# A change to a kernel

A Trainium2 kernel in raw Bass. Each change is traced through the code before it is run; then its result is given, and at the end why.

## The inputs

From the reference program:

~~~python
kernel_name = 'mk_adaln_d1_jaxref_r8_2db6c0'
_drawn_inputs = setup_inputs
def setup_inputs(seed: int=0):
    np.random.seed(seed)
    _w = jnp.asarray
    def _L0_attn_setup():
        import jax, jax.numpy as jnp
        import numpy as np
        BH = 32
        BW = 32
        key = jax.random.key(seed)
        k1, k2, k3, k4 = jax.random.split(key, 4)
        B, S, K, N = (2, 256, 512, 512)
        data = jax.random.normal(k1, (B, S, K), dtype=jnp.float32)
        weight = jax.random.normal(k2, (N, K), dtype=jnp.float32) * 0.02
        bias = jax.random.normal(k3, (N,), dtype=jnp.float32) * 0.02
        Nb, Kb = (N // BH, K // BW)
        block_on = jax.random.uniform(k4, (Nb, Kb)) < 0.3
        mask = jnp.repeat(jnp.repeat(block_on, BH, axis=0), BW, axis=1).astype(jnp.int32)
        return {'data': data, 'mask': mask, 'weight': weight, 'bias': bias}
    _L0_attn_in = _L0_attn_setup()
    def _L0_ffn_setup():
        import jax, jax.numpy as jnp
        import numpy as np
        DIM = 512
        HID = 1376
        R = 16
        SCALING = 32.0 / 16.0
        def _lora_linear(x, w, a, b):
            base = jnp.einsum('bsd,od->bso', x, w)
            low = jnp.einsum('bsr,or->bso', jnp.einsum('bsd,rd->bsr', x, a), b)
            return base + low * SCALING
        key = jax.random.key(seed)
        ks = jax.random.split(key, 10)
        s_in = 1.0 / np.sqrt(DIM)
        s_hid = 1.0 / np.sqrt(HID)
        return {'x': jax.random.normal(ks[0], (4, 256, DIM), jnp.float32), 'w1': jax.random.normal(ks[1], (HID, DIM), jnp.float32) * s_in, 'w3': jax.random.normal(ks[2], (HID, DIM), jnp.float32) * s_in, 'w2': jax.random.normal(ks[3], (DIM, HID), jnp.float32) * s_hid, 'lora_A1': jax.random.normal(ks[4], (R, DIM), jnp.float32) * s_in, 'lora_B1': jax.random.normal(ks[5], (HID, R), jnp.float32) * 0.02, 'lora_A3': jax.random.normal(ks[6], (R, DIM), jnp.float32) * s_in, 'lora_B3': jax.random.normal(ks[7], (HID, R), jnp.float32) * 0.02, 'lora_A2': jax.random.normal(ks[8], (R, HID), jnp.float32) * s_hid, 'lora_B2': jax.random.normal(ks[9], (DIM, R), jnp.float32) * 0.02}
    _L0_ffn_in = _L0_ffn_setup()
    _L0_c = _w((lambda *s: np.random.randn(*s).astype(np.float32) * 0.05)(2, 512))
    _L0_wmod = _w((lambda *s: np.random.randn(*s).astype(np.float32) * 0.05)(512, 6 * 512) * 512 ** (-0.5))
    _d = {'L0_attn_data': _L0_attn_in['data'], 'L0_attn_mask': _L0_attn_in['mask'], 'L0_attn_weight': _L0_attn_in['weight'], 'L0_attn_bias': _L0_attn_in['bias'], 'L0_ffn_w1': _L0_ffn_in['w1'], 'L0_ffn_w3': _L0_ffn_in['w3'], 'L0_ffn_w2': _L0_ffn_in['w2'], 'L0_ffn_lora_A1': _L0_ffn_in['lora_A1'], 'L0_ffn_lora_B1': _L0_ffn_in['lora_B1'], 'L0_ffn_lora_A3': _L0_ffn_in['lora_A3'], 'L0_ffn_lora_B3': _L0_ffn_in['lora_B3'], 'L0_ffn_lora_A2': _L0_ffn_in['lora_A2'], 'L0_ffn_lora_B2': _L0_ffn_in['lora_B2'], 'L0_c': _L0_c, 'L0_wmod': _L0_wmod}
    _x0 = _d['L0_attn_data']
    _d['L0_attn_data'] = jax.random.normal(jax.random.fold_in(jax.random.key(seed), 1), (2, 512, 512), dtype=_x0.dtype)
    del _x0
    return _d
def setup_inputs(seed=0):
    import zlib
    import numpy as np
    out = dict(_drawn_inputs(seed))
    spreads = {}
    factors = {'L0_attn_bias': 8.0}
    for name, (base, spread) in spreads.items():
        noise = np.random.default_rng([zlib.crc32(name.encode()), seed]).standard_normal(out[name].shape)
        drawn = base * np.exp(spread * noise) if base else spread * noise
        out[name] = jnp.asarray(drawn.astype(out[name].dtype))
    for name, factor in factors.items():
        out[name] = (out[name] * factor).astype(out[name].dtype)
    return out
~~~

## The kernel

This version passes the check below. Parts that the changes do not touch are left out, as marked.

~~~python
from contextlib import ExitStack
import numpy as np
import concourse.bass as bass
from concourse import mybir
P = 128
ALU = mybir.AluOpType
ACT = mybir.ActivationFunctionType
AX = mybir.AxisListType
F32 = mybir.dt.float32
F32R = mybir.dt.float32r
I32 = mybir.dt.int32
B, S, D, HID, R = 2, 512, 512, 1376, 16
BLOCK = 32
SCALING = 32.0 / 16.0
EPS = 1e-05
GATE_MIN = 0.25
KT = D // P
T = S // P
TILES = B * T
NORMS = 2 * TILES
HT = -(-HID // P)
WIDTH = [min(P, HID - j * P) for j in range(HT)]
NB = D // BLOCK
HALF = D // 2
SLOTS = 4
EARLY_TILES = 2
WARM_MATMULS = 28
RANKS = 4 * R
QUAD = 32
SHIFT_A, SCALE_A, GATE_A, SHIFT_F, SCALE_F, GATE_F = range(6)
A2_COLS = -(-HT // 2) * P
LORA_B2, LORA_B13 = 0, 2 * D
LORA_A13 = LORA_B13 + HID
LORA_A2 = LORA_A13 + D
LORA_COLS = LORA_A2 + A2_COLS
LORA_FIRST, LORA_EARLY = 2, 4
LORA_CUTS = [(LORA_B13, LORA_B13 + 3 * P), (LORA_A13, LORA_A2), (LORA_A2, LORA_A2 + P), (LORA_B2, LORA_B13),
             (LORA_B13 + 3 * P, LORA_A13), (LORA_A2 + P, LORA_COLS)]
LORA_A = (1, 2, 5)
BLOCK_ONES, KEEP_B, KEEP_A = 0, P, P + 1
HALF_ON = P + 2
KEEP_BIAS = P + 4
IDENT = P + 6
MOD_C = IDENT + P
CONST_COLS = MOD_C + B * KT
PASSES = [(0, 0), (1, 0), (0, 1), (1, 1)]
CHUNKS = 12
LOW_DVE = (8, 9, 10, 11)
WHOLE_DVE = (4, 5, 6, 7, 9, 11)
X1_POOL = (4, 5, 6, 7)
TURN_BANKS = (1, 0, 2, 3)
GATE_COPIES = T
CENTRED = {0: 2, 1: 2, 4: 4, 5: 4, 6: 6, 8: 8, 9: 8, 10: 10}
NORMS_ACT = (2, 5, 8)
NORMS_DVE = (2, 3, 4)
X2_POOL = (0, 1, 2)
STEP_TURN = {3: 0, 4: 1, 5: 2, 6: 3}
MERGES = [("merge", r) for r in range(3 * HT)]
FIRST_MERGES = 2
FILL_H = 2
def side_jobs():
    jobs = [MERGES[2]]
    for s in range(HT):
        jobs += MERGES[3 * (s + 1):3 * (s + 2)]
        if s in STEP_TURN:
            jobs.append(("turn", STEP_TURN[s]))
    return jobs
SIDE_JOBS = side_jobs()
SIDE = {job: n for n, job in enumerate(SIDE_JOBS)}
def build(nc, x, mask, weight, bias, ffn, lora, wmod, consts, out):
    x_rows = x.rearrange("(b p t) d -> b p t d", b=B, p=P)
    out_rows = out.rearrange("b (p t) d -> b p t d", p=P)
    wmod_rows = wmod.rearrange("(k p) n -> p k n", p=P)
    with ExitStack() as ctx:
        def sb(name, shape, dt=F32, at=ctx):
            return at.enter_context(nc.sbuf_tensor(name, shape, dt))
        def sem(name):
            return ctx.enter_context(nc.semaphore(name))
        xt = sb("xt", [P, B, T, D])
        ht_hi = [sb(f"ht_hi{b}", [P, KT, S], F32R) for b in range(B)]
        ht_lo = [sb(f"ht_lo{b}", [P, KT, S], F32R) for b in range(B)]
# ... lines 82 to 98 left out
        def weight_tiles(js, at):
            for j in js:
                up_hi.append(sb(f"w13_hi{j}", [P, KT, 2, WIDTH[j]], F32R, at))
                up_lo.append(sb(f"w13_lo{j}", [P, KT, 2, WIDTH[j]], F32R, at))
                down_hi.append(sb(f"w2_hi{j}", [P, D], F32R, at))
                down_lo.append(sb(f"w2_lo{j}", [P, D], F32R, at))
# ... lines 105 to 130 left out
        acc = [ctx.enter_context(nc.psum_tensor(f"acc{t}", [P, D], F32)) for t in range(T)]
        up_a = ctx.enter_context(nc.psum_tensor("up_a", [P, S], F32))
        up_b = ctx.enter_context(nc.psum_tensor("up_b", [P, S], F32))
        side = [ctx.enter_context(nc.psum_tensor(f"side{n}", [P, 512], F32)) for n in range(2)]
# ... lines 135 to 156 left out
        mask_out = sem("mask_out")
# ... lines 158 to 161 left out
        mod_out = sem("mod_out")
        mod_rows_ready = sem("mod_rows_ready")
# ... lines 164 to 167 left out
        gate_sign_ready = sem("gate_sign_ready")
        gates_ready = sem("gates_ready")
        spread_out = sem("spread_out")
        gate_row_ready = sem("gate_row_ready")
# ... lines 172 to 180 left out
        turned = sem("turned")
        h_ready = sem("h_ready")
        h_by_dve = sem("h_by_dve")
        high_ready = sem("high_ready")
# ... lines 185 to 203 left out
        down_summed = sem("down_summed")
        down_weight_gated = sem("down_weight_gated")
        gated_high_ready = sem("gated_high_ready")
        gated_low_ready = sem("gated_low_ready")
        x2_by_pool = sem("x2_by_pool")
        x2_by_dve = sem("x2_by_dve")
        stored = sem("stored")
        def f32(ap):
            return ap.bitcast(F32)
        def weight_parts(r):
            j, n = divmod(r, 3)
            if n < 2:
                half = slice(n * KT // 2, (n + 1) * KT // 2)
                src = raw[:, r % SLOTS, 0:KT * WIDTH[j]].rearrange("p (k m n) -> p k m n", k=KT // 2, m=2)
                return src, up_hi[j][:, half], up_lo[j][:, half]
            return raw[0:WIDTH[j], r % SLOTS], down_hi[j][0:WIDTH[j]], down_lo[j][0:WIDTH[j]]
        def lora_place(n):
            lo, hi = LORA_CUTS[n]
            return lora_raw[:, lo:hi]
        front = [up_a, up_b, *side]
        def turn_bank(q):
            i, k = divmod(q, KT)
            return (acc[k], acc[TURN_BANKS[k]], (up_a, up_b, *side)[k])[i]
        def attn_bank(b, t):
            return acc[t] if b else front[t]
        def mask_bank(k):
            return acc[0] if k >= 2 else side[0]
        def mod_out_at(second, f):
            if second:
                return up_a[:, f * P:(f + 1) * P]
            return acc[0][:, 2 * P:3 * P] if f else up_b[:, 0:P]
        def cols_at(second, f):
            if second:
                return up_a[:, HALF + f * P:HALF + (f + 1) * P]
            return acc[0][:, 3 * P:4 * P] if f else up_a[:, 0:P]
        def mods_done(q):
            i, k = divmod(q, KT)
            return 3 if PASSES[i][1] else 1 + k // 2
        def merge_bank(r):
            return side[r] if r < FIRST_MERGES else side[SIDE[("merge", r)] % 2]
        def whole_place(q):
            return {2 * KT - 2: g, 2 * KT - 1: gate_row}[q][:] if q in (2 * KT - 2, 2 * KT - 1) else hbuf[:, q % 2]
        def low_done(q):
            by_dve = sum(n in LOW_DVE for n in range(q + 1))
            return (low_by_dve, by_dve) if q in LOW_DVE else (low_by_pool, q + 1 - by_dve)
        def h_done(q):
            by_dve = sum(n in WHOLE_DVE for n in range(q + 1))
            return (h_by_dve, by_dve) if q in WHOLE_DVE else (h_ready, q + 1 - by_dve)
        def x1_done(n):
            by_pool = sum(m in X1_POOL for m in range(n + 1))
            return (x1_by_pool, by_pool) if n in X1_POOL else (x1_by_dve, n + 1 - by_pool)
        def x2_done(n):
            by_pool = sum(m in X2_POOL for m in range(n + 1))
            return (x2_by_pool, by_pool) if n in X2_POOL else (x2_by_dve, n + 1 - by_pool)
        def gate_rows_out(n):
            return (acc[0][:, P:2 * P], front[1][:, 0:P])[n]
        block = ctx.enter_context(nc.Block())
        @block.sync
        def _(sp):
            def load_x(b):
                for t in range(T):
                    sp.dma_start(xt[:, b, t], x_rows[b, :, t]).then_inc(x_loaded[b][t], 16)
            def load_attention(k):
                sp.dma_start(mask_sb[:, k], mask[:, k]).then_inc(mask_loaded[k], 16)
                sp.dma_start(wa[:, k], weight[:, k]).then_inc(wa_loaded[k], 16)
            def load_lora(n):
                lo, hi = LORA_CUTS[n]
                sp.dma_start(lora_place(n), lora[:, lo:hi]).then_inc(lora_loaded[n], 16)
            def load_mod(lo, hi, loaded):
                sp.dma_start(wmod_sb[:, :, lo * D:hi * D], wmod_rows[:, :, lo * D:hi * D]).then_inc(loaded, 16)
            def load_first_mod(f):
                at = slice(f * D, (f + 1) * D)
                sp.dma_start(wmod_sb[:, :, at], wmod_rows[:, :, at]).then_inc(wmod_a_loaded[f], 16)
            load_x(0)
            sp.dma_start(mask_sb[:, 0], mask[:, 0]).then_inc(mask_loaded[0], 16)
            load_first_mod(0)
            sp.dma_start(wa[:, 0], weight[:, 0]).then_inc(wa_loaded[0], 16)
            load_attention(1)
            load_first_mod(1)
            load_attention(2)
            load_attention(3)
            load_mod(GATE_A, SHIFT_F, wmod_ga_loaded)
            load_x(1)
            for n in range(LORA_FIRST):
                load_lora(n)
            load_mod(SHIFT_F, GATE_F, wmod_f_loaded)
            for r in range(3 * HT):
                if r == 2:
                    load_mod(GATE_F, GATE_F + 1, wmod_gf_loaded)
                    for n in range(LORA_FIRST, len(LORA_CUTS)):
                        load_lora(n)
                if r >= SLOTS:
                    sp.wait_ge(w_ready, r - SLOTS + 1)
                sp.dma_start(raw[:, r % SLOTS], ffn[r]).then_inc(raw_loaded[r % SLOTS], 16)
            sp.wait_ge(gates_ready, 2)
            sp.wait_ge(*low_done(2 * KT - 1))
            sp.wait_ge(*low_done(CHUNKS + T - 1))
            for b in reversed(range(B)):
                for q in range(KT):
                    row = q * QUAD + b
                    sp.dma_start(gate_row_f[b][:, q * P:(q + 1) * P],
                                 gates_f[row:row + 1].unsqueeze(1).broadcast_to([1, P, P])
                                 ).then_inc(gate_row_loaded[b], 16)
            for n in range(TILES):
                sp.wait_ge(*x2_done(n))
                sp.dma_start(out_rows[n // T, :, n % T], xt[:, n // T, n % T]).then_inc(stored, 16)
            sp.wait_ge(stored, 16 * TILES)
        @block.gpsimd
        def _(pool):
# ... lines 313 to 315 left out
            nc.gpsimd.memset(f32(ones[:]), 1.0).then_inc(ones_ready, 1)
            def root(n, count):
                pool.wait_ge(moments_ready, n + count)
                at = slice(n, n + count)
                nc.gpsimd.tensor_scalar(rstd[:, at], moments[:, at, 1], EPS, None, ALU.add
                                        ).then_inc(variance_ready, count)
                pool.wait_ge(variance_ready, n + count)
                nc.gpsimd.tensor_tensor(rstd[:, at], rstd[:, at], exponent[:, 0:count], ALU.pow
                                        ).then_inc(rstd_ready, count)
            def low(q):
                i, k = divmod(q, KT)
                b, _ = PASSES[i]
                pool.wait_ge(high_ready, q + 1)
                if q < CHUNKS:
                    pool.wait_ge(*h_done(q))
                    src, tile = whole_place(q), (slice(None), k)
                else:
                    src = work[:, k].rearrange("p (k s) -> p k s", k=KT)
                    tile = (slice(None), slice(None), slice(k * P, (k + 1) * P))
                nc.gpsimd.tensor_tensor(ht_lo[b][tile], src, f32(ht_hi[b][tile]), ALU.subtract
                                        ).then_inc(low_by_pool, 1)
            def spread(j):
                w = WIDTH[j]
                pool.wait_ge(parts_ready, 1 if j < 3 else len(LORA_CUTS))
                pool.wait_ge(half_on_ready, 1)
                if j:
                    pool.wait_ge(merge_out, 3 * (j - 1) + 2)
                for n in range(2):
                    nc.gpsimd.tensor_scalar(b13[:, n, 0:w],
                                            f32(parts[:, LORA_B13 + j * P:LORA_B13 + j * P + w]),
                                            half_on[:, n:n + 1], None, ALU.mult).then_inc(b13_ready, 1)
            def add_x1(n):
                b, t = divmod(n, T)
                pool.wait_ge(attn_gated, n + 1)
                nc.gpsimd.tensor_tensor(xt[:, b, t], mid[n % T], xt[:, b, t], ALU.add).then_inc(x1_by_pool, 1)
            def add_x2(n):
                b, t = divmod(n, T)
                pool.wait_ge(down_gated, n + 1)
                nc.gpsimd.tensor_tensor(xt[:, b, t], raw[:, t], xt[:, b, t], ALU.add).then_inc(x2_by_pool, 1)
            def gate_weight(j):
                w = WIDTH[j]
                dst = gated_sum[j % 2][0:w]
                pool.wait_ge(gate_row_loaded[1], 16 * KT)
                pool.wait_ge(w_ready, 3 * j + 3)
                if j >= 2:
                    pool.wait_ge(gated_low_ready, j - 1)
                nc.gpsimd.tensor_tensor(dst, f32(down_hi[j][0:w]), f32(down_lo[j][0:w]), ALU.add
                                        ).then_inc(down_summed, 1)
                pool.wait_ge(down_summed, j + 1)
                nc.gpsimd.tensor_tensor(dst, dst, gate_row_f[1][0:w], ALU.mult).then_inc(down_weight_gated, 1)
            def gated_low(j):
                w = WIDTH[j]
                pool.wait_ge(gated_high_ready, j + 1)
                nc.gpsimd.tensor_tensor(down_lo[j][0:w], gated_sum[j % 2][0:w], f32(down_hi[j][0:w]), ALU.subtract
                                        ).then_inc(gated_low_ready, 1)
            def masked_weight_low(k):
                pool.wait_ge(wa_high_ready, k + 1)
                nc.gpsimd.tensor_tensor(wa_lo[k][:], wa[:, k], f32(wa_hi[k][:]), ALU.subtract).then_inc(wa_ready, 1)
            pool.wait_ge(ones_ready, 1)
            pool.wait_ge(exponent_ready, 1)
            root(0, 2)
            root(2, 2)
            pool.wait_ge(rstd_ready, 4)
            masked_weight_low(0)
            low(0)
            masked_weight_low(1)
            low(1)
            masked_weight_low(2)
            low(2)
            root(T, 2)
            masked_weight_low(3)
            root(T + 2, 2)
            low(3)
            spread(0)
            low(KT)
            low(KT + 1)
            low(KT + 2)
            low(KT + 3)
            root(2 * T, 2)
            root(2 * T + 2, 2)
            spread(1)
            for n in range(T, TILES):
                add_x1(n)
            spread(2)
            spread(3)
            root(3 * T, 2)
            root(3 * T + 2, 2)
            spread(4)
            spread(5)
            low(12)
            spread(6)
            low(13)
            spread(7)
            low(14)
            spread(8)
            low(15)
            spread(9)
            spread(10)
            gate_weight(0)
# ... lines 415 to 423 left out
        def _(act):
# ... lines 425 to 432 left out
            def bias_high():
                act.wait_ge(bias_loaded, 16 * (P // QUAD))
                nc.scalar.activation(bias_parts[:], bias_raw[:], ACT.Copy).then_inc(bias_high_ready, 1)
            def first_mod_evacuate(f):
                act.wait_ge(mod_out, 1 + f)
                nc.scalar.activation(mod_rows[:, 0, f * P:(f + 1) * P], mod_out_at(0, f), ACT.Copy
                                     ).then_inc(mod_rows_ready, 1)
            def mod_evacuate():
                act.wait_ge(mod_out, 3)
                nc.scalar.activation(mod_rows[:, 1], up_a[:, 0:HALF], ACT.Copy).then_inc(mod_rows_ready, 1)
            def norm(n):
                i, t = divmod(n, T)
                act.wait_ge(centre_ready, CENTRED[n])
                if i:
                    act.wait_ge(turned, KT * i)
                nc.scalar.activation(work[:, t], xt[:, PASSES[i][0], t], ACT.Identity, bias=centre[:, n:n + 1],
                                     scale=rstd[:, n:n + 1]).then_inc(normed_by_act, 1)
            def columns_of(q):
                i, k = divmod(q, KT)
                b, second = PASSES[i]
                return shift[:, second, k, b:b + 1], one_plus[:, second, k, b:b + 1]
            def high(q):
                i, k = divmod(q, KT)
                b, second = PASSES[i]
                act.wait_ge(turned, q + 1)
                if second:
                    act.wait_ge(attn_out, T * (b + 1))
                act.wait_ge(cols_ready, mods_done(q))
                bias_col, scale = columns_of(q)
                nc.scalar.activation(ht_hi[b][:, k], turn_bank(q)[:], ACT.Identity, bias=bias_col, scale=scale
                                     ).then_inc(high_ready, 1)
            def whole(q):
                act.wait_ge(high_ready, q + 1)
                if q >= 2:
                    act.wait_ge(*low_done(q - 2))
                bias_col, scale = columns_of(q)
                nc.scalar.activation(whole_place(q), turn_bank(q)[:], ACT.Identity, bias=bias_col, scale=scale
                                     ).then_inc(h_ready, 1)
            def modulate_tile(t):
                b, second = PASSES[3]
                act.wait_ge(turned, CHUNKS + t + 1)
                act.wait_ge(cols_ready, 3)
                src = side[SIDE[("turn", t)] % 2]
                for k in range(KT):
                    last = nc.scalar.activation(
                        work[:, t, k * P:(k + 1) * P], src[:, k * P:(k + 1) * P], ACT.Identity,
                        bias=shift[:, second, k, b:b + 1], scale=one_plus[:, second, k, b:b + 1])
                last.then_inc(h_ready, 1)
                act.wait_ge(*h_done(CHUNKS + t))
                act.wait_ge(attn_out, TILES)
                nc.scalar.activation(ht_hi[b][:, :, t * P:(t + 1) * P], work[:, t].rearrange("p (k s) -> p k s", k=KT),
                                     ACT.Copy).then_inc(high_ready, 1)
            def weight_high(r):
                act.wait_ge(merged, r + 1)
                src, dst, _ = weight_parts(r)
                nc.scalar.activation(dst, src, ACT.Copy).then_inc(w_high_ready, 1)
            def gated_high(j):
                w = WIDTH[j]
                act.wait_ge(h1_out, j + 3)
                act.wait_ge(down_weight_gated, j + 1)
                nc.scalar.activation(down_hi[j][0:w], gated_sum[j % 2][0:w], ACT.Copy).then_inc(gated_high_ready, 1)
            def gate_size(n):
                act.wait_ge(gate_out, n + 1)
                if n:
                    act.wait_ge(gates_ready, 1)
                nc.scalar.activation(gate_abs[:], gate_rows_out(n), ACT.Abs, scale=2.0
                                     ).then_inc(gate_abs_ready, 1)
            def lora_high(n):
                lo, hi = LORA_CUTS[n]
                act.wait_ge(lora_loaded[n], 16)
                nc.scalar.activation(parts[:, lo:hi], lora_place(n), ACT.Copy).then_inc(parts_high_ready, 1)
            def masked_weight_high(k):
                act.wait_ge(wa_masked, k + 1)
                nc.scalar.activation(wa_hi[k][:], wa[:, k], ACT.Copy).then_inc(wa_high_ready, 1)
            bias_high()
            norm(0)
            norm(1)
            first_mod_evacuate(0)
            masked_weight_high(0)
            high(0)
            whole(0)
            masked_weight_high(1)
            high(1)
            whole(1)
            first_mod_evacuate(1)
            masked_weight_high(2)
            high(2)
            whole(2)
            masked_weight_high(3)
            high(3)
            whole(3)
            norm(T)
            gate_size(0)
            norm(T + 1)
            norm(T + 2)
            lora_high(0)
            high(4)
            high(5)
            high(6)
            high(7)
            for n in range(1, len(LORA_CUTS)):
                lora_high(n)
            mod_evacuate()
            norm(2 * T)
            norm(2 * T + 1)
            gate_size(1)
            norm(2 * T + 2)
            weight_high(0)
            weight_high(1)
            high(8)
            high(9)
            whole(8)
            high(10)
            high(11)
            whole(10)
            weight_high(2)
            for s in range(B * HT):
                w = WIDTH[s % HT]
                more = s + 1 < HT
                act.wait_ge(h1_out, s + 1)
                if s:
# ... lines 554 to 569 left out
        def _(dve):
            nc.vector.memset(f32(ht_lo[1][:, 0]), 1.0).then_inc(warm_ready, 1)
            def moment(n):
                i, t = divmod(n, T)
                b, second = PASSES[i]
                if second:
                    dve.wait_ge(*x1_done(T * b + t))
                else:
                    dve.wait_ge(x_loaded[b][t], 16)
                if n >= 2:
                    dve.wait_ge(moments_ready, n - 1)
                nc.vector.bn_stats(stats[:, n % 2], xt[:, b, t]).then_inc(stats_ready, 1)
                dve.wait_ge(stats_ready, n + 1)
                nc.vector.bn_aggr(moments[:, n], stats[:, n % 2]).then_inc(moments_ready, 1)
            def norm(n):
                i, t = divmod(n, T)
                b, _ = PASSES[i]
                dve.wait_ge(rstd_ready, n + 1)
                if i:
                    dve.wait_ge(turned, KT * i)
                nc.vector.tensor_scalar(work[:, t], xt[:, b, t], moments[:, n, 0:1], rstd[:, n:n + 1],
                                        ALU.subtract, ALU.mult).then_inc(normed, 1)
            def centres(n):
                dve.wait_ge(rstd_ready, n + 2)
                at = slice(n, n + 2)
                nc.vector.scalar_tensor_tensor(centre[:, at], moments[:, at, 0], -1.0, rstd[:, at],
                                               ALU.mult, ALU.mult).then_inc(centre_ready, 2)
            def low(q):
                i, k = divmod(q, KT)
                b, _ = PASSES[i]
                dve.wait_ge(high_ready, q + 1)
                dve.wait_ge(*h_done(q))
                nc.vector.tensor_tensor(ht_lo[b][:, k], whole_place(q), f32(ht_hi[b][:, k]), ALU.subtract
                                        ).then_inc(low_by_dve, 1)
            def whole(q):
                i, k = divmod(q, KT)
                b, second = PASSES[i]
                dve.wait_ge(high_ready, q + 1)
                dve.wait_ge(cols_ready, mods_done(q))
                if q not in (2 * KT - 2, 2 * KT - 1):
                    dve.wait_ge(*low_done(q - 2))
                nc.vector.tensor_scalar(whole_place(q), turn_bank(q)[:], one_plus[:, second, k, b:b + 1],
                                        shift[:, second, k, b:b + 1], ALU.mult, ALU.add).then_inc(h_by_dve, 1)
            def first_columns(f):
                dve.wait_ge(cols_out, 1 + f)
                src = cols_at(0, f).rearrange("p (v c b) -> p v c b", v=2, c=2)
                ks = slice(2 * f, 2 * f + 2)
                nc.vector.tensor_copy(shift[:, 0, ks], src[:, 0, :, 0:B])
                nc.vector.tensor_scalar(one_plus[:, 0, ks], src[:, 1, :, 0:B], 1.0, None, ALU.add
                                        ).then_inc(cols_ready, 1)
            def columns():
                dve.wait_ge(cols_out, 3)
                src = up_a[:, HALF:2 * HALF].rearrange("p (f v c b) -> p v f c b", f=2, v=2, c=2)
                nc.vector.tensor_copy(shift[:, 1].rearrange("p (f c) b -> p f c b", f=2), src[:, 0, :, :, 0:B])
                nc.vector.tensor_scalar(one_plus[:, 1].rearrange("p (f c) b -> p f c b", f=2),
                                        src[:, 1, :, :, 0:B], 1.0, None, ALU.add).then_inc(cols_ready, 1)
            def mask_sum(k):
                dve.wait_ge(mask_loaded[k], 16)
                nc.vector.tensor_reduce(mask_part[:, k * NB:(k + 1) * NB],
                                        mask_sb[:, k].rearrange("p (n c) -> p n c", c=BLOCK),
                                        AX.X, ALU.add).then_inc(mask_summed, 1)
            def mask_on(k):
                blocks = slice(k * NB, (k + 1) * NB)
                dve.wait_ge(mask_out, k + 1)
                nc.vector.tensor_scalar(block_on[:, blocks], mask_bank(k)[:, blocks], 0.0, None, ALU.is_gt
                                        ).then_inc(block_on_ready, 1)
            def mask_weight(k):
                blocks = slice(k * NB, (k + 1) * NB)
                dve.wait_ge(block_on_ready, k + 1)
                dve.wait_ge(wa_loaded[k], 16)
                tile = wa[:, k].rearrange("p (n c) -> p n c", c=BLOCK)
                nc.vector.tensor_tensor(tile, tile, block_on[:, blocks].unsqueeze(2).broadcast_to([P, NB, BLOCK]),
                                        ALU.mult).then_inc(wa_masked, 1)
            def gates_of(n):
                dst = (gates_a, gates_f)[n]
                dve.wait_ge(gate_abs_ready, n + 1)
                nc.vector.tensor_scalar(dst[:], gate_rows_out(n), 0.0, -0.5, ALU.is_ge, ALU.add
                                        ).then_inc(gate_sign_ready, 1)
                dve.wait_ge(gate_sign_ready, n + 1)
                nc.vector.scalar_tensor_tensor(dst[:], gate_abs[:], 2 * GATE_MIN, dst[:], ALU.max, ALU.mult
                                               ).then_inc(gates_ready, 1)
            def gate_copy(q):
                dve.wait_ge(spread_out, 1)
                dve.wait_ge(block_on_ready, KT)
                src = acc[q][:, 2 * P:(2 + B) * P].rearrange("p (b n) -> p b n", b=B)
                nc.vector.tensor_copy(mask_sb[:, 0:B, q * P:(q + 1) * P].bitcast(F32), src
                                     ).then_inc(gate_row_ready, 1)
            def lora_part(n):
                lo, hi = LORA_CUTS[n]
                keep = KEEP_A if n in LORA_A else KEEP_B
                dve.wait_ge(parts_high_ready, n + 1)
                nc.vector.scalar_tensor_tensor(parts[:, lo:hi], f32(parts[:, lo:hi]), const[:, keep:keep + 1],
                                               lora_place(n), ALU.mult, ALU.add).then_inc(parts_ready, 1)
            def bias_part():
                dve.wait_ge(bias_high_ready, 1)
                nc.vector.scalar_tensor_tensor(bias_parts[:], f32(bias_parts[:]), const[:, KEEP_BIAS:KEEP_BIAS + 1],
                                               bias_raw[:], ALU.mult, ALU.add).then_inc(bias_ready, 1)
            def attn_gate(n):
                b, t = divmod(n, T)
                dve.wait_ge(attn_out, n + 1)
                dve.wait_ge(gate_row_ready, GATE_COPIES)
                if b:
                    dve.wait_ge(*x1_done(n - T))
                nc.vector.tensor_tensor(mid[n % T], attn_bank(b, t)[:], gate_row_a[b], ALU.mult).then_inc(attn_gated, 1)
            def add_x1(n):
                b, t = divmod(n, T)
                dve.wait_ge(attn_gated, n + 1)
                nc.vector.tensor_tensor(xt[:, b, t], mid[n % T], xt[:, b, t], ALU.add).then_inc(x1_by_dve, 1)
            def merge(r):
                src, _, _ = weight_parts(r)
                rows = WIDTH[r // 3] if r % 3 == 2 else P
                cols = D if r % 3 == 2 else KT * WIDTH[r // 3]
                dve.wait_ge(raw_loaded[r % SLOTS], 16 * (r // SLOTS + 1))
                dve.wait_ge(merge_out, r + 1)
                w = raw[0:rows, r % SLOTS, 0:cols]
                nc.vector.scalar_tensor_tensor(w, merge_bank(r)[0:rows, 0:cols], SCALING, w,
                                               ALU.mult, ALU.add).then_inc(merged, 1)
            def weight_low(r):
                src, high, low_part = weight_parts(r)
                dve.wait_ge(w_high_ready, r + 1)
                nc.vector.tensor_tensor(low_part, src, f32(high), ALU.subtract).then_inc(w_ready, 1)
            def down_end(n):
                b, t = divmod(n, T)
                dve.wait_ge(down_out, n + 1)
                if b:
                    nc.vector.tensor_tensor(xt[:, b, t], acc[t][:], xt[:, b, t], ALU.add).then_inc(x2_by_dve, 1)
                    return
                dve.wait_ge(gate_row_loaded[b], 16 * KT)
                nc.vector.tensor_tensor(raw[:, t], acc[t][:], gate_row_f[b][:], ALU.mult).then_inc(down_gated, 1)
                if n in X2_POOL:
                    return
                dve.wait_ge(down_gated, n + 1)
                nc.vector.tensor_tensor(xt[:, b, t], raw[:, t], xt[:, b, t], ALU.add).then_inc(x2_by_dve, 1)
            moment(0)
            moment(1)
            moment(2)
            centres(0)
            moment(3)
            dve.wait_ge(const_loaded, 16)
            nc.vector.tensor_copy(half_on[:], const[:, HALF_ON:HALF_ON + 2]).then_inc(half_on_ready, 1)
            bias_part()
            mask_sum(0)
            norm(2)
            norm(3)
            mask_on(0)
            mask_weight(0)
            first_columns(0)
            mask_sum(1)
            mask_on(1)
            mask_weight(1)
            mask_sum(2)
            mask_on(2)
            first_columns(1)
            mask_weight(2)
            mask_sum(3)
            mask_on(3)
            mask_weight(3)
            moment(4)
            moment(5)
            moment(6)
            centres(T)
            moment(7)
            gates_of(0)
            centres(T + 2)
            norm(T + 3)
            for q in TURN_BANKS:
                gate_copy(q)
            lora_part(0)
            whole(4)
            whole(5)
            whole(6)
            whole(7)
            attn_gate(0)
            attn_gate(1)
            attn_gate(2)
            attn_gate(3)
            add_x1(0)
            add_x1(1)
            add_x1(2)
            add_x1(3)
            moment(2 * T)
            moment(2 * T + 1)
            moment(2 * T + 2)
            moment(2 * T + 3)
            centres(2 * T)
            columns()
            lora_part(1)
            centres(2 * T + 2)
            norm(2 * T + 3)
            gates_of(1)
            merge(0)
            merge(1)
            for n in range(LORA_FIRST, LORA_EARLY):
                lora_part(n)
            weight_low(0)
            weight_low(1)
            whole(9)
            low(8)
            low(9)
            attn_gate(T)
            whole(11)
            low(10)
            low(11)
            merge(2)
            attn_gate(T + 1)
            merge(3)
            attn_gate(T + 2)
            merge(4)
            weight_low(2)
            weight_low(3)
            attn_gate(T + 3)
            weight_low(4)
            for s in range(B * HT):
                w = WIDTH[s % HT]
                more = s + 1 < HT
                if 0 < s <= HT - 1:
                    weight_low(3 * (s + 1) - 1)
                if more and s:
                    merge(3 * (s + 1))
                    merge(3 * (s + 1) + 1)
                    weight_low(3 * (s + 1))
                    weight_low(3 * (s + 1) + 1)
                dve.wait_ge(silu_ready, s + 1)
                dve.wait_ge(h3_out, s + 1)
                nc.vector.tensor_tensor(g[0:w], up_b[0:w], g[0:w], ALU.mult).then_inc(g_ready, 1)
                if more:
                    merge(3 * (s + 1) + 2)
                dve.wait_ge(g_high_ready, s + 1)
                nc.vector.tensor_tensor(g_lo[s % 2][0:w], g[0:w], f32(g_hi[s % 2][0:w]),
                                        ALU.subtract).then_inc(g_low_ready, 1)
                if s == 0:
                    for n in range(LORA_EARLY, len(LORA_CUTS)):
                        lora_part(n)
                if s == 1:
                    for n in range(3 * T, 4 * T):
                        moment(n)
                if s in (1, 2):
                    n = 3 * T + 2 * (s - 1)
                    norm(n)
                    norm(n + 1)
                if s == HT:
                    for n in range(T):
# ... lines 812 to 815 left out
        def _(pe):
            def free_side(job):
                n = SIDE[job]
                if n < 2:
                    pe.wait_ge(*h_done(CHUNKS - 2 + n))
                else:
                    kind, index = SIDE_JOBS[n - 2]
                    if kind == "turn":
                        pe.wait_ge(*h_done(CHUNKS + index))
                    else:
                        pe.wait_ge(merged, index + 1)
                return side[n % 2]
            def turn(q):
                i, k = divmod(q, KT)
                pe.wait_ge(normed_by_act, NORMS_ACT[i])
                pe.wait_ge(normed, NORMS_DVE[i])
                if i == 1:
                    pe.wait_ge(gate_row_ready, k + 1)
                elif i == 2 and k == 0:
                    pe.wait_ge(attn_gated, T)
                    pe.wait_ge(cols_ready, 3)
                elif i == 2 and k == 1:
                    pe.wait_ge(gates_ready, 2)
                elif i == 2:
                    pe.wait_ge(merged, k - 1)
                dst = turn_bank(q)
                for t in range(T):
                    last = nc.tensor.transpose(dst[:, t * P:(t + 1) * P], work[:, t, k * P:(k + 1) * P], ident)
                last.then_inc(turned, 1)
            def turn_tile(t):
                dst = free_side(("turn", t))
                pe.wait_ge(normed, NORMS_DVE[-1] + t + 1)
                for k in range(KT):
                    last = nc.tensor.transpose(dst[:, k * P:(k + 1) * P], work[:, t, k * P:(k + 1) * P], ident)
                last.then_inc(turned, 1)
            def fill(count):
                for _ in range(count):
                    nc.tensor.matmul(side[1][:], ht_lo[1][:, 0, 0:P], ht_lo[1][:, 0], start=True, stop=True)
            def mod_products(second, f):
                if second:
                    pe.wait_ge(wmod_f_loaded, 16)
                    pe.wait_ge(attn_gated, 1)
                else:
                    pe.wait_ge(wmod_a_loaded[f], 16)
                    if f:
                        pe.wait_ge(*h_done(0))
                dst = mod_out_at(second, f)
                for k in range(KT):
                    for q in range(4):
                        at = (SHIFT_F * D if second else 0) + f * D + q * P
                        last = nc.tensor.matmul(dst[q * QUAD:(q + 1) * QUAD], silu_c[:, k],
                                                wmod_sb[:, k, at:at + P], start=(k == 0), stop=(k == KT - 1))
                if f or not second:
                    last.then_inc(mod_out, 1)
            def first_columns(f):
                pe.wait_ge(mod_rows_ready, 1 + f)
                nc.tensor.transpose(cols_at(0, f), mod_rows[:, 0, f * P:(f + 1) * P], ident).then_inc(cols_out, 1)
            def columns():
                pe.wait_ge(mod_rows_ready, 3)
                for f in range(2):
                    last = nc.tensor.transpose(cols_at(1, f), mod_rows[:, 1, f * P:(f + 1) * P], ident)
                last.then_inc(cols_out, 1)
            def gate_rows(n):
                vector = GATE_F if n else GATE_A
                if n:
                    pe.wait_ge(wmod_gf_loaded, 16)
                    pe.wait_ge(attn_gated, 2)
                else:
                    pe.wait_ge(wmod_ga_loaded, 16)
                    pe.wait_ge(block_on_ready, KT)
                for k in range(KT):
                    for q in range(4):
                        at = vector * D + q * P
                        last = nc.tensor.matmul(gate_rows_out(n)[q * QUAD:(q + 1) * QUAD], silu_c[:, k],
                                                wmod_sb[:, k, at:at + P], start=(k == 0), stop=(k == KT - 1))
                last.then_inc(gate_out, 1)
            def gate_spread():
                pe.wait_ge(gates_ready, 1)
                pe.wait_ge(cols_ready, 2)
                pe.wait_ge(h_ready, KT)
                for b in range(B):
                    for q in range(KT):
                        rows = slice(q * QUAD, (q + 1) * QUAD)
                        row = q * QUAD + b
                        last = nc.tensor.matmul(acc[q][:, (2 + b) * P:(3 + b) * P],
                                                ident[rows, row:row + 1].broadcast_to([QUAD, P]), gates_a[rows],
                                                start=True, stop=True)
                last.then_inc(spread_out, 1)
            def mask_blocks(k):
                blocks = slice(k * NB, (k + 1) * NB)
                pe.wait_ge(mask_summed, k + 1)
                if k:
                    pe.wait_ge(block_on_ready, k)
                if k >= 2:
                    pe.wait_ge(h_ready, 1)
                nc.tensor.matmul(mask_bank(k)[:, blocks], const[:, BLOCK_ONES:BLOCK_ONES + P], mask_part[:, blocks],
                                 start=True, stop=True).then_inc(mask_out, 1)
            def attend_bias(b, ts=range(T)):
                if b:
                    pe.wait_ge(gate_row_ready, GATE_COPIES)
                for t in ts:
                    if b:
                        pe.wait_ge(*h_done(KT + TURN_BANKS.index(t)))
                    rows = slice(t * QUAD, (t + 1) * QUAD)
                    nc.tensor.matmul(attn_bank(b, t)[:], ones[rows], bias_parts[rows], start=True, stop=False)
            def attend(b, k, m, ts=range(T)):
                if m == 0:
                    pe.wait_ge(high_ready, KT * b + k + 1)
                    if b == 0:
                        pe.wait_ge(wa_high_ready, k + 1)
                elif m == 1:
                    if b == 0:
                        pe.wait_ge(wa_ready, k + 1)
                else:
                    pe.wait_ge(*low_done(KT * b + k))
                h, w = ((ht_hi, wa_hi), (ht_hi, wa_lo), (ht_lo, wa_hi))[m]
                for t in ts:
                    nc.tensor.matmul(attn_bank(b, t)[:], h[b][:, k, t * P:(t + 1) * P], w[k][:], start=False, stop=False)
            def attend_last(b):
                k = KT - 1
                pe.wait_ge(high_ready, KT * (b + 1))
# ... lines 937 to 946 left out
            def merge(r):
                j, n = divmod(r, 3)
                w = WIDTH[j]
                if r < FIRST_MERGES:
                    pe.wait_ge(attn_gated, T)
                    pe.wait_ge(parts_ready, 2)
                else:
                    free_side(("merge", r))
                dst = merge_bank(r)
                if n < 2:
                    pe.wait_ge(b13_ready, 2 * (j + 1))
                    for k in range(KT // 2):
                        at = LORA_A13 + (n * KT // 2 + k) * P
                        last = nc.tensor.matmul(dst[:, k * 2 * w:(k + 1) * 2 * w], parts[:, at:at + P],
                                                b13[:, :, 0:w], start=True, stop=True)
                else:
                    at, b2 = LORA_A2 + (j // 2) * P, LORA_B2 + j % 2 * D
                    last = nc.tensor.matmul(dst[0:w], parts[:, at:at + w], parts[:, b2:b2 + D], start=True, stop=True)
                last.then_inc(merge_out, 1)
# ... lines 966 to 980 left out
            def down(s, t):
                b, j = divmod(s, HT)
                w = WIDTH[j]
                pe.wait_ge(g_low_ready, s + 1)
                pe.wait_ge(*((gated_low_ready, j + 1) if b else (w_ready, 3 * j + 3)))
                if j == 0:
                    pe.wait_ge(*((down_gated, t + 1) if b else (attn_gated, T + t + 1)))
                hi, lo = (h[s % 2][0:w, t * P:(t + 1) * P] for h in (g_hi, g_lo))
                nc.tensor.matmul(acc[t][:], hi, down_hi[j][0:w], start=(j == 0), stop=False)
                nc.tensor.matmul(acc[t][:], hi, down_lo[j][0:w], start=False, stop=False)
                last = nc.tensor.matmul(acc[t][:], lo, down_hi[j][0:w], start=False, stop=(j == HT - 1))
                if j == HT - 1:
                    last.then_inc(down_out, 1)
            pe.wait_ge(warm_ready, 1)
            for _ in range(WARM_MATMULS):
                nc.tensor.matmul(acc[0][:], ht_lo[1][:, 0, 0:P], ht_lo[1][:, 0], start=True, stop=True)
            pe.wait_ge(silu_c_ready, 1)
            mask_blocks(0)
            mod_products(0, 0)
            turn(0)
            first_columns(0)
            turn(1)
            turn(2)
            fill(FILL_H)
            mask_blocks(1)
            pe.wait_ge(ones_ready, 1)
            pe.wait_ge(bias_ready, 1)
            pe.wait_ge(cols_ready, 1)
            pe.wait_ge(block_on_ready, 2)
            attend_bias(0)
            attend(0, 0, 0)
            turn(3)
            attend(0, 0, 1)
            mod_products(0, 1)
            attend(0, 0, 2)
            first_columns(1)
            mask_blocks(2)
            attend(0, 1, 0)
            attend(0, 1, 1)
            mask_blocks(3)
            attend(0, 1, 2)
            attend(0, 2, 0)
            attend(0, 2, 1)
            gate_rows(0)
            attend(0, 2, 2)
            gate_spread()
            attend(0, 3, 0)
            turn(4)
            turn(5)
            turn(6)
            turn(7)
            attend_last(0)
            attend_bias(1, TURN_BANKS[:3])
            attend(1, 0, 0, TURN_BANKS[:3])
            attend_bias(1, TURN_BANKS[3:])
            attend(1, 0, 0, TURN_BANKS[3:])
            attend(1, 0, 1)
            attend(1, 0, 2)
            mod_products(1, 0)
            mod_products(1, 1)
            attend(1, 1, 0)
            columns()
            attend(1, 1, 1)
            attend(1, 1, 2)
            gate_rows(1)
            attend(1, 2, 0)
            merge(0)
            merge(1)
            turn(8)
            turn(9)
            turn(10)
            turn(11)
            attend(1, 2, 1)
            attend(1, 2, 2)
            attend_last(1)
            pe.wait_ge(parts_ready, LORA_EARLY)
            merge(2)
            for s in range(B * HT):
                more = s + 1 < HT
                if s == HT:
                    pe.wait_ge(high_ready, CHUNKS + T)
                    pe.wait_ge(low_by_pool, CHUNKS + T - len(LOW_DVE))
                pe.wait_ge(*((silu_ready, s) if s else h_done(2 * KT)))
                up(s, 0, up_a, h1_out)
                if more and s != 1:
                    merge(3 * (s + 1))
                    merge(3 * (s + 1) + 1)
                pe.wait_ge(*((g_ready, s) if s else h_done(2 * KT + 1)))
                up(s, 1, up_b, h3_out)
                if s == 1:
# ... lines 1071 to 1082 left out
def launch_inputs(x, mask, weight, bias, w1, w3, w2, a1, b1, a3, b3, a2, b2, c, wmod):
    def by_feature(m):
        return m.reshape(KT, P, -1).transpose(1, 0, 2)
    ffn = np.zeros((3 * HT, P, D), np.float32)
    for j, w in enumerate(WIDTH):
        both = np.stack([by_feature(up[j * P:j * P + w].T) for up in (w1, w3)], axis=2)
        ffn[3 * j:3 * j + 2, :, 0:KT * w] = both.reshape(P, 2, KT * w).transpose(1, 0, 2)
        ffn[3 * j + 2, 0:w] = w2[:, j * P:j * P + w].T
    def stack(rows):
        return np.tile(rows, (RANKS // R, 1))
# ... lines 1093 to 1115 left out
    return {
# ... lines 1117 to 1119 left out
        "bias": np.tile(bias, (2, 1)),
# ... lines 1121 to 1125 left out
def kernel(L0_attn_data, L0_attn_mask, L0_attn_weight, L0_attn_bias, L0_ffn_w1, L0_ffn_w3, L0_ffn_w2,
# ... lines 1127 to 1135 left out
    for name, a in launch_inputs(*(np.asarray(g) for g in given)).items():
        a = np.ascontiguousarray(a)
        arrays[f"in_{name}"] = a
        args[name] = nc.dram_tensor(f"in_{name}", a.shape, mybir.dt.from_np(a.dtype), kind="ExternalInput").ap()
    out = nc.dram_tensor("out", (B, S, D), F32, kind="ExternalOutput").ap()
    build(nc, out=out, **args)
    return run_bass_kernel_spmd(nc, [arrays], core_ids=[0]).results[0]["out"]
~~~

## The check

Each version is built for the chip and then run in the instruction-level simulator with its race detector on. The run must end, and the outputs must be finite and agree with the reference within bounds. A version can fail by a data race, a semaphore race, a deadlock, NaN or inf, wrong values, a read of memory that it has not written, or a refusal by the build. The simulator fills memory that was never written with NaN and refuses most reads of bytes that still belong to an earlier tile.

## Change 1, to the kernel above

~~~diff
--- before.py
+++ after.py
@@ -50,9 +50,9 @@
 X1_POOL = (4, 5, 6, 7)
 TURN_BANKS = (1, 0, 2, 3)
 GATE_COPIES = T
-CENTRED = {0: 2, 1: 2, 4: 4, 5: 4, 6: 6, 8: 8, 9: 8, 10: 10}
-NORMS_ACT = (2, 5, 8)
-NORMS_DVE = (2, 3, 4)
+CENTRED = {0: 2, 1: 2, 4: 4, 5: 4, 8: 6, 9: 6, 10: 8}
+NORMS_ACT = (2, 4, 7)
+NORMS_DVE = (2, 4, 5)
 X2_POOL = (0, 1, 2)
 STEP_TURN = {3: 0, 4: 1, 5: 2, 6: 3}
 MERGES = [("merge", r) for r in range(3 * HT)]
@@ -282,8 +282,8 @@
             load_first_mod(1)
             load_attention(2)
             load_attention(3)
+            load_x(1)
             load_mod(GATE_A, SHIFT_F, wmod_ga_loaded)
-            load_x(1)
             for n in range(LORA_FIRST):
                 load_lora(n)
             load_mod(SHIFT_F, GATE_F, wmod_f_loaded)
@@ -383,9 +383,10 @@
             masked_weight_low(2)
             low(2)
             root(T, 2)
+            low(3)
+            root(T + 2, 2)
+            pool.wait_ge(gates_ready, 1)
             masked_weight_low(3)
-            root(T + 2, 2)
-            low(3)
             spread(0)
             low(KT)
             low(KT + 1)
@@ -522,9 +523,8 @@
             high(3)
             whole(3)
             norm(T)
+            norm(T + 1)
             gate_size(0)
-            norm(T + 1)
-            norm(T + 2)
             lora_high(0)
             high(4)
             high(5)
@@ -719,19 +719,19 @@
             mask_weight(1)
             mask_sum(2)
             mask_on(2)
+            mask_weight(2)
             first_columns(1)
-            mask_weight(2)
             mask_sum(3)
             mask_on(3)
             mask_weight(3)
             moment(4)
             moment(5)
             moment(6)
+            moment(7)
             centres(T)
-            moment(7)
+            norm(T + 2)
+            norm(T + 3)
             gates_of(0)
-            centres(T + 2)
-            norm(T + 3)
             for q in TURN_BANKS:
                 gate_copy(q)
             lora_part(0)
@@ -777,8 +777,8 @@
             merge(4)
             weight_low(2)
             weight_low(3)
+            weight_low(4)
             attn_gate(T + 3)
-            weight_low(4)
             for s in range(B * HT):
                 w = WIDTH[s % HT]
                 more = s + 1 < HT
@@ -1009,22 +1009,22 @@
             pe.wait_ge(block_on_ready, 2)
             attend_bias(0)
             attend(0, 0, 0)
+            mod_products(0, 1)
             turn(3)
+            mask_blocks(2)
             attend(0, 0, 1)
-            mod_products(0, 1)
+            first_columns(1)
             attend(0, 0, 2)
-            first_columns(1)
-            mask_blocks(2)
+            mask_blocks(3)
             attend(0, 1, 0)
             attend(0, 1, 1)
-            mask_blocks(3)
             attend(0, 1, 2)
             attend(0, 2, 0)
             attend(0, 2, 1)
+            attend(0, 2, 2)
             gate_rows(0)
-            attend(0, 2, 2)
+            attend(0, 3, 0)
             gate_spread()
-            attend(0, 3, 0)
             turn(4)
             turn(5)
             turn(6)
~~~

### Trace

1. Hunks in order.
- Constants: `CENTRED`, `NORMS_ACT`, `NORMS_DVE` recounted (`centre_ready`, `normed_by_act`, `normed`).
- SP: `load_x(1)` moves ahead of `load_mod(GATE_A, ...)`.
- Pool: `low(3)` earlier, `masked_weight_low(3)` later behind a new `gates_ready` wait.
- ACT: `norm(T + 2)` removed, `gate_size(0)` after `norm(T + 1)`.
- DVE: `mask_weight(2)` before `first_columns(1)`; `centres(T + 2)` removed; `norm(T + 2)` added; `gates_of(0)` later; `weight_low(4)` before `attn_gate(T + 3)`.
- PE: `mod_products(0, 1)`, `first_columns(1)` and `mask_blocks(2)`, `mask_blocks(3)` (all `acc[0]`) earlier; `gate_rows(0)` and `gate_spread()` later.

2. Counts. `centres` runs for n = 0, 4, 8, 10, so `centre_ready` reads 2, 4, 6, 8. Norms 4 and 5 need 4, norms 8 and 9 need 6, norm 10 needs 8, as `CENTRED` now says. ACT norms 0,1 | 4,5 | 8,9,10 give 2, 4, 7. DVE norms 2,3 | 6,7 | 11 give 2, 4, 5, and `turn_tile` waits for 6 to 9 after norms 12 to 15. DVE `norm(6)` waits `rstd_ready` 7 and `turned` 4. `root(T + 2, 2)` raises `rstd_ready` from 6 to 8 in one increment, like the existing `norm(2)` wait on 3. The counts agree.

3. Is there a cycle in the new order?
- PE `mod_products(0, 1)` needs `h_ready` 1. ACT `whole(0)` needs only `turned` 1 and `cols_ready` 1.
- `mask_blocks(2)` needs `mask_summed` 3 and `block_on_ready` 2, both given by DVE without further PE work.
- PE `first_columns(1)` needs `mod_rows_ready` 2. ACT `first_mod_evacuate(1)` follows `whole(1)` and waits `mod_out` 2, already issued.
- `mask_blocks(3)` needs DVE `mask_sum(3)`, which follows DVE `first_columns(1)`; its `cols_out` 2 was issued earlier on PE.
- Pool `low(3)` needs `h_ready` 4. ACT `masked_weight_high(3)` needs `wa_masked` 4, which follows `mask_out` 4.
- `gates_ready` 1 needs DVE norms 6 and 7 (`root(6, 2)` precedes the pool wait) and `gate_out` 1.
- PE work before `gate_rows(0)` needs `wa_ready` and `low_by_pool` only up to 3. `attend(0, 3, 0)` is m = 0 and waits `wa_high_ready`.
`attend_last` is partly left out; it sits after `gate_spread`, which already waits `gates_ready` 1. No cycle appears.

4. Does moving `mod_products(0, 1)` collide in `acc[0]`? Its start=True matmuls write `acc[0][:, 2P:3P]` after `whole(0)` has read the bank, and `high(0)` precedes `whole(0)` through `high_ready`. `turn(3)` writes `acc[3]`. The PE side holds.

5. `mask_blocks(2)` writes `acc[0][:, 32:48]` straight after, and increments `mask_out` to 3. Two readers of `acc[0]` now become ready:
- ACT `first_mod_evacuate(1)` waits only `mod_out` 2, then reads `acc[0][:, 256:384]`.
- PE `mask_blocks(2)` waits `mask_summed` 3, `block_on_ready` 2, `h_ready` 1.
- DVE `mask_on(2)` waits `mask_out` 3, then reads `acc[0][:, 32:48]`.

What orders the ACT read against the PE write or the DVE read? In the passing order `first_columns(1)`, with `pe.wait_ge(mod_rows_ready, 1 + f)` = 2, stood before `mask_blocks(2)`. That wait put the ACT read ahead of both. It now comes after `mask_blocks(2)`.

`h_ready` 1 covers only `whole(0)`, which precedes the evacuation on ACT. `block_on_ready` 2 and `mask_summed` 3 come from DVE `mask_on(1)` and `mask_sum(2)`, which trace back to `mask_blocks(1)` and `wa_loaded[1]`, not to `mod_rows_ready` 2. In the other direction ACT waits on `wa_masked` 2 and `turned` 2 before the evacuation, never on `mask_out` 3 or `block_on_ready` 3; its `wa_masked` 3 wait comes afterwards.

All accesses span 128 partitions of one 2 KiB bank. The Trainium skill, PSUM — Partial Sum Buffer, states that two engines on one bank and quadrant collide even at disjoint columns, read against read included. The ACT read is therefore unordered against the PE write and against the DVE read.

6. A second place in `acc[0]`: PE `first_columns(1)` writes `acc[0][:, 384:512]`, waiting only `mod_rows_ready` 2. DVE `mask_on(2)` reads the same bank. Before, the transpose completed ahead of `mask_out` 3. Now `mask_blocks(2)` precedes it and no `block_on_ready` 3 wait lies between: `attend(0, 0, 1)` waits `wa_ready` 1 only. The passing DVE order had `mask_on(2)` before DVE `first_columns(1)`, which is kept. This is another unordered pair on the bank.

7. Remaining places.
- `mask_blocks(3)` waits `mask_summed` 4, and `mask_sum(3)` follows DVE `first_columns(1)` with no wait on `cols_ready`. That relation is the same as before the change.
- `gate_rows(0)` keeps `block_on_ready` KT.
- `load_x(1)` has its own semaphores.
- `weight_low(4)` waits `w_high_ready` 5 after `merge(4)`. The ACT loop that supplies it is left out.
- No new operands or space are introduced.

8. Weighing. Counts and deadlock checks close. The bytes in steps 5 and 6 are disjoint, so a purely byte-wise detector would see nothing, and the values would stay right. The check counts a PSUM bank conflict as a data race, and the missing order holds on every schedule. The forecast is a data race on `acc[0]`, first between `first_mod_evacuate(1)` and `mask_blocks(2)` or `mask_on(2)`.

Verdict before the run: it fails with a data race (chance of passing: 14 in 100).

### Result

The version failed with a data race.

~~~text
PsumBankConflict: PSUM bank conflict (core 0): Activation READ(acc0) and the earlier PE WRITE(acc0) both use PSUM bank 0, partitions 0-31, and nothing orders them: the earlier instruction is PE instruction #90 and engine Activation is only synchronized with PE instructions through #85.
Prior Instruction I-1439 :  PE Matmult wait:S[h_ready]>=1 out=[dt.float32@acc0_set+32:[[512, 128], [1, 16]]] in=[dt.float32@mask_part_set+32:[[64, 128], [1, 16]], dt.float32@const_set:[[270, 128], [1, 128]]] start_tensor_calc=True stop_tensor_calc=True tile_size=(128, 128) tile_position=(0, 0)  update:S[mask_out]++1
Current Instruction I-439 : ACT Activation wait:S[mod_out]>=2 out=[dt.float32@mod_rows_set+128:[[512, 128], [1, 128]]] in=[dt.float32@acc0_set+256:[[512, 128], [1, 128]], 0, 1, 0] func=ActivationFunctionType.Copy  update:S[mod_rows_ready]++1
~~~

## Trying a fix

Step 5 found this: PE #90 is `mask_blocks(2)`, writing `acc[0]` from column 32; the Activation is `first_mod_evacuate(1)`, reading from column 256. Placing `mask_blocks(2)` after `first_columns(1)` restores its `mod_rows_ready` 2 wait and also cures step 6's transpose against `mask_on(2)`.

~~~diff
--- before.py
+++ after.py
@@ -1012,7 +1012,7 @@
             mod_products(0, 1)
             turn(3)
-            mask_blocks(2)
             attend(0, 0, 1)
             first_columns(1)
+            mask_blocks(2)
             attend(0, 0, 2)
             mask_blocks(3)
~~~

`mask_blocks(2)` now follows the ACT read, and `mask_out` 3 puts the transpose before `mask_on(2)`. `mask_blocks(3)` still waits for `block_on_ready` 3 and for `mask_summed` 4, behind the DVE read of the columns. ACT reaches the evacuation without `mask_out` 3, so no cycle arises, and no count changes. The remaining risk is a hidden second fault, chiefly in `weight_low(4)`, whose supplier in the ACT loop is left out. Chance of passing: 88 in 100.

The patched version passed the check.

The run confirms that the move closes both `acc[0]` conflicts of steps 5 and 6 and leaves no deadlock; the patched version was not run on a chip. It is a cure. It gives up the place of `mask_blocks(2)` ahead of `attend(0, 0, 1)`, yet the job still precedes `attend(0, 0, 2)`. The forecast's doubt about `weight_low(4)` rested on left-out lines. The printed code shows no other place to mend.

## Why change 1 failed

The deciding rule comes from the Trainium skill, PSUM — Partial Sum Buffer: two engines may not use one bank and quadrant unordered, even at disjoint columns. In the passing kernel, `pe.wait_ge(mod_rows_ready, 1 + f)` inside the earlier `first_columns(1)` protected the ACT read. By that page a chip would be harmed if the two accesses overlap: error 1004, and colliding reads can return wrong data (not run).

The trace in hindsight. Step 5 decided it: its finding on the moved wait and its columns 32:48 and 256:384 hold. The result bears out step 8's forecast: the check flags disjoint bytes within one bank. Step 8's remark that the values would stay right does not hold for a chip, where accesses that collide can return wrong data though their bytes are disjoint. Step 3 named too few waits for `whole(0)`: it also waits for `high_ready` 1 and stands on ACT behind `masked_weight_high(0)`, which waits for `wa_masked` 1. PE jobs ahead of `mod_products(0, 1)` supply what these need, so step 3's finding of no cycle is unaffected.

The conflict in step 6 and the pair of the ACT read and `mask_on(2)` in step 5 were not reported by the first run, and no run tested either alone. In the patched version the ACT read and the transpose both precede `mask_out` 3, for which `mask_on(2)` waits. Step 3's remark on `attend_last` and step 7's on `weight_low(4)` rested on left-out lines.

To carry over. When an engine's jobs that use one PSUM bank and quadrant are reordered, even at different columns, list the waits each moved job jumps over, because a wait inside a neighbouring job may have been what kept another engine's access off that bank and quadrant.
